# A change to a kernel

A Trainium2 kernel in raw Bass. Each change is traced through the code before it is run; then its result is given, and at the end why.

## The inputs

From the reference program:

~~~python
kernel_name = 'mk_gnn_preln_d4_gnn_r8_776d1c'
~~~

The reference program's inputs, by name, type and shape:

~~~text
x: float32 [12500, 128]
src: int32 [200000]
dst: int32 [200000]
edge_attr_128: float32 [200000, 128]
edge_attr_3: float32 [200000, 3]
edge_type_8: int32 [200000]
edge_weight: float32 [200000]
L0_gnn_bases: float32 [4, 128, 128]
L0_gnn_w_comp: float32 [8, 4]
L1_gnn_W_up0: float32 [32, 32]
L1_gnn_W_up1: float32 [32, 32]
L1_gnn_mlp_w0: float32 [8, 64]
L1_gnn_mlp_b0: float32 [64]
L1_gnn_mlp_w1: float32 [64, 64]
L1_gnn_mlp_b1: float32 [64]
L1_gnn_mlp_w2: float32 [64, 128]
L1_gnn_mlp_b2: float32 [128]
L1_gnn_W_out0: float32 [64, 32]
L1_gnn_W_out1: float32 [64, 32]
L2_gnn_Wl: float32 [128, 128]
L2_gnn_bl: float32 [128]
L2_gnn_W0: float32 [128, 128]
L2_gnn_b0: float32 [128]
L2_gnn_W2: float32 [128, 128]
L2_gnn_b2: float32 [128]
L2_gnn_gamma: float32 [128]
L2_gnn_beta: float32 [128]
L3_gnn_W1: float32 [128, 128]
L3_gnn_b1: float32 [128]
L3_gnn_W2: float32 [128, 128]
L3_gnn_b2: float32 [128]
~~~

## The kernel

This version passes the check below. Parts that the changes do not touch are left out, as marked.

~~~python
import concourse.bass as bass
from concourse import mybir
from contextlib import ExitStack
P = 128
NODES = 12500
EDGES = 200000
FEAT = 128
RELS = 8
BASES = 4
MUL = 32
CENTERS = 8
GT = 8
IG = 4
IT = GT * IG
ITS = -(-EDGES // (P * IT))
GROUPS = ITS * IG
TILES = GROUPS * GT
W = 80
UNITS = 25
UB = 4
UN = UB * P
NB = UB * UNITS
NP = NB * P
# ... lines 24 to 29 stand in the diff
X_PARTS = ((0, 24), (24, 52), (52, 76), (76, NB))
RES = dict(wup=128, woa=128, wob=128, ew=IG * 128, w1b=128, w2p=256, w2t=128, wlt=128,
           bl=128, gamma=128, beta=128, g1=128, g2=128, gb1=128, gb2=128,
           ident=128, mb0=1, mb1=1, cb0=1, ncen=1, rowm=3, rowno=1, eps=1)
# ... lines 34 to 40 left out
RES_AT, RES_N = offsets(RES)
EARLY_AT, EARLY_N = offsets(EARLY)
EARLY_FROM = 3072
def gnn_kernel(nc, x, src, dst, srcl, dstl, etype, eweight, radii, evec, rbf, resident, early, out):
# ... lines 45 to 51 left out
    ds = bass.ds
    tab0 = nc.dram_tensor("tab0", [NP * RELS, FEAT], fp32).ap()
    tabs = [tab0] + [nc.dram_tensor(f"tab{p}", [NP, FEAT], fp32).ap() for p in range(1, 5)]
# ... lines 55 to 61 left out
    accs = [nc.dram_tensor(f"acc{c}", [NP, FEAT], fp32).ap() for c in range(COPIES)]
    ctx = ExitStack()
    with ctx:
        def sb(name, shape, dt=fp32):
            return ctx.enter_context(nc.sbuf_tensor(name, shape, dt))
        def sem(name):
            return ctx.enter_context(nc.semaphore(name))
        X = sb("X", [P, NB, FEAT])
        A0 = sb("A0", [P, NP])
        A1 = sb("A1", [P, NP])
        WORK = sb("WORK", [P, 9568])
        R = sb("R", [P, RES_N])
# ... lines 74 to 85 left out
        BANK = [ctx.enter_context(nc.psum_tensor(f"BANK{b}", [P, 512], fp32)) for b in range(8)]
        def res(name, rows=P):
            a, b = RES_AT[name]
            return R[0:rows, a:b]
        def work(at, n, rows=P):
            return WORK[0:rows, at:at + n]
        def early_w(name, rows=P):
            a, b = EARLY_AT[name]
            return work(EARLY_FROM + a, b - a, rows)
# ... lines 95 to 100 left out
        emb = work(8448, 512)
# ... lines 102 to 111 left out
        dsts_i = work(4096, TILES).bitcast(i32)
        dpart_i = work(4096 + TILES, TILES).bitcast(i32)
        dst_bits = work(4096 + 2 * TILES, TILES).bitcast(bf16).rearrange("p (k n) -> p k n", k=2)
        rbf_t = A0[:, 0:2048].rearrange("p (s n) -> p s n", s=2)
        srow = A0[:, 2048:3072].bitcast(i16).rearrange("p (s n) -> p s n", s=2)
        drow = A0[:, 3072:4096].bitcast(i16).rearrange("p (s n) -> p s n", s=2)
        twin = A0[:, 4096:4352].rearrange("p (s f) -> p s f", s=2)
        pick = A0[:, 4352:6400].rearrange("p (s n) -> p s n", s=2)
        same = A0[:, 6400:8448].rearrange("p (s t e) -> p s t e", s=2, t=GT)
        hs2 = A0[:, 8448:9472].rearrange("p (s n) -> p s n", s=2)
# ... lines 122 to 128 stand in the diff
        trow = work(4096, 2 * UN).rearrange("p (s b f) -> p s b f", s=2, b=UB)
        stat = work(5120, 6 * NB).rearrange("p (b c) -> p b c", c=6)
        rstd = work(5720, NB)
        nmr = work(5820, NB)
        mean = work(5920, NB)
        var = work(6020, NB)
        dif = work(6120, NB)
# ... lines 136 to 143 left out
        dst_i = A0[:, 0:TILES].bitcast(i32)
        typ_i = A0[:, 2 * TILES:3 * TILES].bitcast(i32)
        idx_i = A0[:, 3 * TILES:4 * TILES].bitcast(i32)
# ... lines 147 to 154 left out
        dstl_i = A0[0:LIN, 4 * TILES:4 * TILES + 2048].bitcast(i32)
        srcl_i = A0[0:LIN, 4 * TILES + 2048:4 * TILES + 4096].bitcast(i32)
# ... lines 157 to 163 left out
        s_ewt, s_dsts = sem("s_ewt"), sem("s_dsts")
# ... lines 165 to 168 left out
        s_zero0 = [sem(f"s_zero0{p}") for p in range(5)]
# ... lines 170 to 188 left out
        emb_pad = sem("emb_pad")
# ... lines 190 to 193 left out
        zero_out = sem("zero_out")
        pick_ok, same_ok, rows_mm, m_cp, comb_mm, scat_ok = (
            sem(n) for n in ("pick_ok", "same_ok", "rows_mm", "m_cp", "comb_mm", "scat_ok"))
# ... lines 197 to 205 stand in the diff
        hrow_ok, turned, ht_ok, made, row_ok = (sem(n) for n in ("hrow_ok", "turned", "ht_ok", "made", "row_ok"))
        made0, row0_a, row0_v = sem("made0"), sem("row0_a"), sem("row0_v")
        normed, affine, keep_ok = sem("normed"), sem("affine"), sem("keep_ok")
# ... lines 209 to 211 left out
        credits = [(staged, 2), (projected, 2), (added, 2), (hrow_ok, 2), (turned, 2), (ht_ok, 2), (made, 2),
                   (row_ok, 2), (made0, UB + 1), (row0_a, 2), (row0_v, 2), (hist_mm, 1), (deg_ok, 1),
                   (h1_mm, 1), (h1_ok, 1), (h2_mm, 1), (h2_ok, 1), (w_mm, 1), (c_mm, 4), (c_ok, 2), (m_mm, 2),
                   (same0_ok, 2), (rows_mm, 4), (same_ok, 3), (m_cp, 2), (comb_mm, 4), (scat_ok, 2), (ring_free, IG - 1)]
# ... lines 216 to 221 stand in the diff
        def apart(eng):
            eng.sem_inc(carried, 1)
        def stored(k, s):
            tables = sum(UNITS // 2 + (s == (j + 1) % 2) for j in range(1, k))
            return 1 + (16 * (NB // 2 + tables) if k else 0)
        def slot(k, s):
# ... lines 228 to 238 stand in the diff
            turns = (UNITS - by) // 2
            with eng.Fori(0, turns) as i:
                for s in range(2):
                    first(2 * i + s + by, (s + by) % 2)
                    second(2 * i + s, s)
            for u in range(2 * turns, UNITS):
                if u + by < UNITS:
                    first(u + by, (u + by) % 2)
                second(u, u % 2)
        def units_before(k, stages):
            return UNITS * sum(1 for j in stages if j < k)
        SUMS = (1, 2, 3, 4, 5)
# ... lines 251 to 254 left out
        def _(sp):
            sp.dma_start(dst_i, dst).then_inc(s_dst, 16)
            sp.dma_start(work(EARLY_FROM, EARLY_N), early).then_inc(s_early, 16)
            for c, (lo, hi) in enumerate(X_PARTS):
                sp.dma_start(X[:, lo:hi, :], x[lo:hi].rearrange("b p f -> p b f")).then_inc(s_x[c], 16)
# ... lines 260 to 276 left out
            nr = rounds(sp)
            def store_rows(k, table):
                view = table.rearrange("(b p) f -> b p f", p=P)
                def store(u, s):
                    s = slot(k, s)
                    sp.wait_ge(row_ok, units_before(k, ROWS) + u + 3)
                    sp.dma_start(view[ds(UB * u, UB)].rearrange("b p f -> p b f"), trow[:, s]).then_inc(row_out[s], 16)
                each_unit(sp, store)
# ... lines 285 to 292 left out
            def index_pass(p):
                with sp.Fori(0, nr) as r:
                    with sp.Fori(0, ITS) as i:
                        n = r * ITS + i
                        for h in range(2):
                            load_indices(p, h, i, n)
                            for k in range(2 if p == 0 else 0):
                                g = 4 * n + 2 * h + k
                                sp.wait_ge(same0_ok, g + 1)
                                sp.dma_start(srow0[:, k], srow_d[ds(4 * i + 2 * h + k, 1), :].to_broadcast([P, GT * P]))\
# ... lines 303 to 318 left out
            sp.wait_ge(s_rows_out, 32)
            index_pass(0)
            sp.wait_ge(s_sidx, 1)
            sp.dma_start(sidx.rearrange("i p t -> p i t"), sidx_i.rearrange("p (i t) -> p i t", t=IT)).then_inc(s_sidx_out, 16)
# ... lines 323 to 328 stand in the diff
            apart(sp)
            with sp.Fori(0, nr) as r:
                with sp.Fori(0, ITS) as i:
                    n = r * ITS + i
                    load_indices(1, 0, i, n)
                    sp.wait_ge(h1_mm, 4 * n + 1)
                    sp.dma_start(emb[0:64, :], emb_d[ds(i, 1)].rearrange("a q n -> (a q) n")).then_inc(emb_in, 16)
                    for h in range(2):
                        if h == 1:
                            load_indices(1, 1, i, n)
                        sp.wait_ge(msg_ok[0], 8 * n + 4 * h + 4)
# ... lines 340 to 350 stand in the diff
            with sp.Fori(0, nr) as r:
                sp.wait_ge(moved[2], 2 * r + 1)
                apart(sp)
                with sp.Fori(0, ITS) as i:
                    n = r * ITS + i
                    for j in range(IG):
# ... lines 357 to 363 left out
                        apart(sp)
                        sp.wait_ge(same_ok, g + 2)
                        sp.dma_start(rbf_t[:, k], rbf[ds(4 * i + j, 1)].rearrange("a p n -> (a p) n")).then_inc(rbf_in[k], 16)
                        sp.dma_start(srow[:, k], srow_d[ds(4 * i + j, 1), :].to_broadcast([P, GT * P])).then_inc(rbf_in[k], 16)
                        sp.dma_start(drow[0:W, k], drow_d[ds(4 * i + j, 1), :].to_broadcast([W, GT * P])).then_inc(rbf_in[k], 16)
                        sp.dma_start(twin[0:W, k], tabs[2][ds(start, W), :]).then_inc(rbf_in[k], 16)
                        if k == 1:
                            sp.wait_ge(ring_free, 4 * n + 2 * h + 2)
                            sp.dma_start(IDX[:, h, :], sidx[ds(i, 1), :, 16 * h:16 * h + 16]
                                         .rearrange("a p t -> (a p) t")).then_inc(idx_in[h], 16)
            for c in range(COPIES):
# ... lines 375 to 387 stand in the diff
            index_pass(4)
            store_rows(5, out)
            for s in range(2):
                sp.wait_ge(row_out[s], stored(6, s))
        @block.gpsimd
        def _(pool):
# ... lines 394 to 397 left out
            nr = rounds(pool)
            pool.wait_ge(s_idx0, 16)
            pool.wait_ge(s_rows_out, 32)
            pool.memset(A0[:, :], 0.0).then_inc(s_zero0[0], 1)
            def scatter_pass():
                def turn2(n, is_first):
                    for j in range(IG):
                        if j % 2 == 0:
                            pool.wait_ge(idx_in[j // 2], 16 * (2 * ITS * nr + n + 1))
                        for t in range(GT):
                            if t % 4 == 0:
                                pool.wait_ge(scat_ok, 2 * (4 * n + j) + t // 4 + 3)
                            c = t % COPIES
                            if not (is_first and j == 0 and t < COPIES):
                                pool.wait_ge(scat[c], 16 * (2 * (4 * n + j) + t // COPIES))
                            if t == COPIES - 1:
                                pool.sem_inc(ring_free, 1)
                            else:
                                apart(pool)
                            col = GT * (j % 2) + t
                            pool.indirect_dma_start(accs[c], bass.IndirectOffsetOnAxis(IDX[:, j // 2, col:col + 1], 0),
                                                    ring[:, j, t, :], None, compute_op=ALU.add).then_inc(scat[c], 16)
                with pool.Fori(0, nr) as r:
                    turn2(r * ITS, True)
                    with pool.Fori(0, ITS - 1) as i:
                        turn2(r * ITS + i + 1, False)
                    for c in range(COPIES):
                        pool.wait_ge(scat[c], 16 * 2 * GROUPS * (r + 1))
            for p in range(5):
# ... lines 427 to 433 stand in the diff
                    pool.memset(A0[:, :], 0.0).then_inc(s_zero0[3], 1)
                    continue
                with pool.Fori(0, nr) as r:
                    with pool.Fori(0, ITS) as i:
                        n = r * ITS + i
                        for j in range(IG):
                            if j % 2 == 0:
                                pool.wait_ge(idx_in[j // 2], 16 * (p * ITS * nr + n + 1))
# ... lines 442 to 445 left out
                            apart(pool)
                            for t in range(GT):
                                c = GT * (j % 2) + t
                                pool.indirect_dma_start(ring[:, j, t, :], None, tabs[p],
                                                        bass.IndirectOffsetOnAxis(IDX[:, j // 2, c:c + 1], 0))\
                                    .then_inc(rows_in[p][j], 16)
                if p == 0:
                    pool.wait_ge(acc_done[0], 2 + GROUPS * nr)
                    apart(pool)
                    pool.wait_ge(s_sidx_out, 16)
                    pool.memset(A1[:, :], 0.0).then_inc(s_zero1, 1)
                if p < 4:
                    pool.wait_ge(staged, 2 + units_before(p + 2, STAGED))
                    pool.memset(A0[:, :], 0.0).then_inc(s_zero0[p + 1], 1)
        @block.scalar
        def _(act):
            act.dma_start(R[:, :], resident).then_inc(s_res, 16)
            act.wait_ge(s_res, 16)
            def root(which):
                act.wait_ge(s_var, which + 1)
                nc.scalar.activation(rstd, var, ACT.Sqrt, bias=res("eps")).then_inc(s_sd, 1)
# ... lines 467 to 469 left out
            def stage_sums(k):
                halves = (A0, A1) if k == 2 else (A0,)
                def copy(u, s):
                    act.wait_ge(projected, units_before(k, SUMS) + u + 1)
                    for a, half in enumerate(halves):
                        last = nc.scalar.activation(stage[:, slot(k, s), a, :], half[:, ds(UN * u, UN)], ACT.Copy)
                    last.then_inc(staged, 1)
# ... lines 477 to 479 left out
            def h_rows(k, u, s):
                act.wait_ge(turned, units_before(k, HROWS) + u + 1)
                for b in range(UB):
                    at = ds(UB * u + b, 1)
                    last = nc.scalar.activation(hrow[:, turn_slot(k, s), b, :], X[:, at, :].rearrange("p b f -> p (b f)"), ACT.Relu,
                                                bias=nmr[:, at], scale=rstd[:, at])
                last.then_inc(hrow_ok, 1)
            def half_rows0(u, s):
                for b in range(UB):
                    act.wait_ge(made0, UB * u + b + UB + 2)
                    act.wait_ge(row_out[b % 2], stored(0, 0) + 16 * (UB // 2 * u + b // 2))
                    nc.scalar.activation(t0row[:, b % 2, 0:512], BANK[4 + 2 * (b % 2)][:, :], ACT.Copy).then_inc(row0_a, 1)
            ahead(act, 2, lambda u, s: h_rows(0, u, s), half_rows0)
            nr = rounds(act)
# ... lines 494 to 503 left out
            act.wait_ge(acc_done[0], 2 + GROUPS * nr)
# ... lines 505 to 507 left out
            def transposed_rows(k, which):
                act.wait_ge(s_norm, which + 1)
                def rows(u, s):
                    h_rows(k, u, s)
                    if k == 2:
                        act.wait_ge(hrow_ok, units_before(k, HROWS) + u + 3)
                        nc.scalar.activation(A1[:, ds(UN * u, UN)], hrow[:, turn_slot(k, s)].rearrange("p b f -> p (b f)"),
                                             ACT.Copy).then_inc(keep_ok, 1)
                each_unit(act, rows)
            transposed_rows(1, 1)
            with act.Fori(0, nr) as r:
                with act.Fori(0, ITS) as i:
                    for j in range(IG):
# ... lines 521 to 523 left out
                        nc.scalar.activation(h1, BANK[0][:, :], ACT.Silu, bias=res("mb0")).then_inc(h1_ok, 1)
                        act.wait_ge(h2_mm, g + 2)
                        act.wait_ge(w_mm, 2 * g + 1)
                        nc.scalar.activation(h2, BANK[1][:, :], ACT.Silu, bias=res("mb1")).then_inc(h2_ok, 1)
            act.wait_ge(acc_done[1], 2 + GROUPS * nr)
# ... lines 529 to 531 left out
            def silu2(m, s):
                act.wait_ge(c_mm, m + 5)
                act.wait_ge(m_mm, m + 1)
                nc.scalar.activation(hs2[:, s], BANK[s][:, :], ACT.Silu, bias=res("cb0")).then_inc(c_ok, 1)
            def copy_m(m, s):
                act.wait_ge(m_mm, m + 3)
                act.wait_ge(msg_ok[1], m + 7)
                nc.scalar.activation(mout[:, s], BANK[2 + s][:, :], ACT.Copy).then_inc(m_cp, 1)
            def copy_sums(n, j, m, s):
                act.wait_ge(comb_mm, m + 5)
                if s == 0:
# ... lines 543 to 549 stand in the diff
                def turn2(n, is_last):
                    for q in range(2 * IG):
                        if q + 1 < 2 * IG or not is_last:
                            silu2(8 * n + q + 1, (q + 1) % 2)
# ... lines 554 to 559 left out
                with act.Fori(0, ITS - 1) as i:
# ... lines 561 to 564 left out
            def own_norm(u, s):
                for b in range(UB):
                    c = UB * u + b
                    h = A1[:, ds(P * c, P)]
                    last = nc.scalar.activation(h, h, ACT.Identity, bias=nmr[:, ds(c, 1)], scale=rstd[:, ds(c, 1)])
                last.then_inc(normed, 1)
            each_unit(act, own_norm)
            root(4)
            act.wait_ge(s_norm, 5)
            def h_of_layer3(u, s):
                for b in range(UB):
                    c = UB * u + b
                    last = nc.scalar.activation(A1[:, ds(P * c, P)], X[:, ds(c, 1), :].rearrange("p b f -> p (b f)"),
                                                ACT.Relu, bias=nmr[:, ds(c, 1)], scale=rstd[:, ds(c, 1)])
                last.then_inc(normed, 1)
            each_unit(act, h_of_layer3)
            for p in (3, 4):
                act.wait_ge(acc_done[p], 2 + GROUPS * nr)
# ... lines 583 to 586 left out
        def _(v):
            done = [0]
            def step(ins):
                done[0] += 1
                ins.then_inc(chain, 1)
                v.wait_ge(chain, done[0])
# ... lines 593 to 604 left out
            v.tensor_reduce(dmax[:, 0:1], DREL[:, :], AX.X, ALU.max).then_inc(s_dmax, 1)
# ... lines 606 to 613 left out
            nr = rounds(v)
# ... lines 615 to 638 left out
            v.tensor_scalar(res("woa")[32:64, :], res("woa")[32:64, :], 3.0 ** -0.5, None, ALU.mult).then_inc(s_ew, 1)
            v.wait_ge(s_cmm, 1)
            v.tensor_copy(CW[:, :], BANK[7][:, 0:128]).then_inc(s_cok, 1)
            def finish_stats(which):
                v.wait_ge(stats, UNITS * (which + 1))
# ... lines 644 to 654 left out
            def row_stats(rows_of, b0):
                for b in range(UB):
                    at = ds(b0 + b, 1)
                    last = v.bn_stats(stat[:, at, :].rearrange("p b c -> p (b c)"), rows_of(b))
                last.then_inc(stats, 1)
# ... lines 660 to 668 left out
            v.tensor_tensor(dstl_s.rearrange("p (g n) -> p g n", g=2), lin,
                            low.unsqueeze(2).to_broadcast([LIN, 2, GT * P]), ALU.subtract).then_inc(s_rows16, 1)
# ... lines 671 to 676 left out
            def split_bits(ints, part, bits):
                step(v.tensor_scalar(part, ints, P - 1, None, ALU.bitwise_and))
                step(v.tensor_copy(bits[:, 0], part))
                step(v.tensor_scalar(part, ints, 7, None, ALU.logical_shift_right))
                step(v.tensor_copy(bits[:, 1], part))
            split_bits(srcs_i, part_i, src_bits)
            step(v.tensor_copy(beforeb, early_w("before")))
            finish_stats(0)
            def turned_rows(k, u, s):
                v.wait_ge(turned, units_before(k, HROWS) + u + 3)
                if k == 0:
                    v.wait_ge(made0, UB * u + 1)
                else:
                    v.wait_ge(made, units_before(k, (1, 2)) + u + 1)
                s = turn_slot(k, s)
                v.tensor_copy(hT[:, s].rearrange("p b f -> p (b f)"), BANK[2 + s][:, :]).then_inc(ht_ok, 1)
            def half_rows0(u, s):
                for b in range(UB):
                    v.wait_ge(made0, UB * u + b + UB + 2)
                    v.wait_ge(row_out[b % 2], stored(0, 0) + 16 * (UB // 2 * u + b // 2))
                    v.tensor_copy(t0row[:, b % 2, 512:1024], BANK[5 + 2 * (b % 2)][:, :]).then_inc(row0_v, 1)
            ahead(v, 1, lambda u, s: turned_rows(0, u, s), half_rows0)
            v.wait_ge(s_ewt, 16)
            def begin_edges(i, n):
# ... lines 701 to 703 left out
                v.tensor_reduce(vlen, vsq, AX.X, ALU.add).then_inc(y_step, 1)
# ... lines 705 to 709 left out
            def finish_edges(i, n):
                v.wait_ge(root_ok, n + 1)
                v.tensor_scalar(vlen, vlen, 1e-12, None, ALU.add).then_inc(y_step, 1)
# ... lines 713 to 736 left out
            def accumulate(p, i, j, g):
# ... lines 738 to 744 left out
                v.tensor_tensor(part, part, BANK[4 + j % 2][:, 0:W], ALU.add).then_inc(acc_done[p], 1)
            def move_windows(p, r):
                v.wait_ge(sel_ready[p], GROUPS * (r + 1))
                v.tensor_scalar(DREL[:, :], DREL[:, :], float(W), None, ALU.subtract).then_inc(moved[p], 1)
                v.tensor_scalar(ADDR[:, :], ADDR[:, :], float(W), float(ADDR_MAX), ALU.add, ALU.min).then_inc(moved[p], 1)
            def reset_windows(p):
                v.wait_ge(moved[p], 2 * nr + 1)
                step(v.tensor_scalar(DREL[:, :], DREL[:, :], NRW[:, 0:1], None, ALU.add))
                step(v.tensor_copy(ADDR[:, :], ADDR0[:, :]))
            def plain_pass(p):
# ... lines 755 to 757 left out
                v.wait_ge(s_zero0[p], 1)
                with v.Fori(0, nr) as r:
# ... lines 760 to 768 left out
                    with v.Fori(0, ITS) as i:
                        n = r * ITS + i
                        for j in range(IG):
# ... lines 772 to 776 left out
                            if p in COUNTED:
# ... lines 778 to 780 left out
                                for k, (at, wide) in enumerate(((0, P), (P, NB))):
                                    last = v.tensor_tensor(oh[:, :, at:at + wide],
# ... lines 783 to 785 left out
                                last.then_inc(oh_ready, 1)
                            if p == 0:
                                v.wait_ge(srow0_in[j % 2], 16 * (2 * n + j // 2 + 1))
                                for t in range(GT):
                                    tile = GT * (4 * i + j) + t
                                    last = v.scalar_tensor_tensor(
# ... lines 792 to 794 left out
                                last.then_inc(same0_ok, 1)
                            select(p, i, j, g)
                            if p in COUNTED:
                                v.wait_ge(hist_mm, c + 2)
                                v.wait_ge(deg_ok, c + 1)
                                v.tensor_tensor(deg, deg, BANK[6][:, 0:NB], ALU.add).then_inc(deg_ok, 1)
# ... lines 801 to 805 left out
            def sums(k, add):
                def unit(u, s):
                    v.wait_ge(projected, units_before(k, SUMS) + u + 3)
                    add(u, slot(k, s))
                each_unit(v, unit)
            def add_to(k, rows, scale):
                def add(u, s):
                    some = rows[:, ds(UB * u, UB), :]
                    v.scalar_tensor_tensor(out=some, in0=BANK[s][:, :].rearrange("p (b f) -> p b f", b=UB), scalar=scale,
                                           in1=some, op0=ALU.mult, op1=ALU.add).then_inc(added, 1)
                    v.wait_ge(added, units_before(k, SUMS) + u + 3)
                    row_stats(lambda b: rows[:, ds(UB * u + b, 1), :].rearrange("p b f -> p (b f)"), UB * u)
                return add
            plain_pass(0)
            def clip_degrees(k):
                v.wait_ge(deg_ok, (k + 1) * (GROUPS * nr) + 1)
# ... lines 822 to 825 left out
            v.wait_ge(same0_ok, GROUPS * nr + 2)
# ... lines 827 to 829 left out
            v.tensor_tensor(sidx_i, sidx_f, srcs_i, ALU.add).then_inc(s_sidx, 1)
# ... lines 831 to 834 left out
            A1r = A1[:, :].rearrange("p (b f) -> p b f", f=FEAT)
            def table_rows(k):
                def made_rows(u, s):
                    v.wait_ge(made, units_before(k, (1, 2)) + u + 3)
# ... lines 839 to 849 left out
            def messages1(i, j, s, m):
                h, t0 = j // 2, GT * (j % 2) + 4 * s
                w4 = BANK[2 + s][:, :].rearrange("p (t k m) -> p t k m", t=4, k=4)
                rows = ring[:, j, 4 * s:4 * s + 4, :]
# ... lines 854 to 865 left out
                v.tensor_tensor(ubuf, m2[:, :, 0], m2[:, :, 1], ALU.add).then_inc(s_u, 1)
                v.tensor_tensor(M[:, :, 0:32], w4[:, :, 0], sc, ALU.mult)
                v.wait_ge(s_u, 2 * m + 1)
                v.tensor_tensor(ubuf, ubuf, m2[:, :, 2], ALU.add).then_inc(s_u, 1)
# ... lines 870 to 873 left out
                v.tensor_tensor(m2, vv, w4[:, :, 2].unsqueeze(2).to_broadcast([P, 4, 3, 32]), ALU.mult).then_inc(msg_ok[0], 1)
            for s in range(2):
                v.wait_ge(row_out[s], stored(2, s))
            v.memset(emb[64:128, :], 0.0).then_inc(emb_pad, 1)
            v.wait_ge(s_zero0[1], 1)
            v.wait_ge(s_zero1, 1)
            with v.Fori(0, nr) as r:
                v.wait_ge(moved[1], 2 * r + 1)
                apart(v)
# ... lines 883 to 895 left out
                with v.Fori(0, ITS - 1) as i:
                    turn1(i + 1, False)
                accumulate(1, ITS - 1, IG - 1, (r + 1) * GROUPS - 1)
                move_windows(1, r)
            reset_windows(1)
# ... lines 901 to 910 stand in the diff
                v.wait_ge(rows_mm, 2 * g + 2)
                v.tensor_scalar(pick[0:W, j % 2], drow[0:W, j % 2], NODE[0:W, 0:1], None, ALU.is_equal).then_inc(pick_ok, 1)
            def same_source(n, j):
                g = 4 * n + j
# ... lines 915 to 917 left out
                for t in range(GT):
                    c = GT * j + t
                    last = v.tensor_scalar(same[:, j % 2, t, :], srow[:, j % 2, P * t:P * t + P], srcc[:, c:c + 1], None,
                                           ALU.is_equal)
                last.then_inc(same_ok, 1)
            with v.Fori(0, nr) as r:
                v.wait_ge(moved[2], 2 * r + 1)
                apart(v)
                def turn2(n, is_last):
                    for j in range(IG):
                        after = (n, j + 1) if j + 1 < IG else (n + 1, 0)
                        more = j + 1 < IG or not is_last
                        for s in range(2):
# ... lines 931 to 936 left out
                            v.tensor_tensor(msg2[:, s].rearrange("p t f -> p (t f)"), mout[:, s], BANK[4 + s][:, :],
# ... lines 938 to 943 left out
                with v.Fori(0, ITS - 1) as i:
                    turn2(n0 + i, False)
                turn2(n0 + ITS - 1, True)
                v.wait_ge(pick_ok, GROUPS * (r + 1))
                v.tensor_scalar(NODE[:, :], NODE[:, :], float(W), None, ALU.add).then_inc(moved[2], 1)
# ... lines 949 to 956 stand in the diff
                some = X[:, ds(UB * u, UB), :]
                v.wait_ge(normed, u + 1)
                v.tensor_tensor(tmp, A1r[:, ds(UB * u, UB), :], res("gamma").unsqueeze(1).to_broadcast([P, UB, FEAT]),
                                ALU.mult).then_inc(affine, 1)
                v.wait_ge(affine, 2 * u + 1)
                v.tensor_tensor(some, some, tmp, ALU.add).then_inc(affine, 1)
                v.wait_ge(affine, 2 * u + 2)
                row_stats(lambda b: x_block(UB * u + b), UB * u)
            each_unit(v, add_layer2)
            finish_stats(4)
            def rows3(u, s):
                used = 8 * (u - s)
                s = slot(3, s)
                v.wait_ge(normed, UNITS + u + 1)
                v.wait_ge(row_out[s], stored(3, s) + used)
                v.tensor_tensor(trow[:, s], A1r[:, ds(UB * u, UB), :],
                                DEG[:, 0, ds(UB * u, UB)].unsqueeze(2).to_broadcast([P, UB, FEAT]), ALU.mult)\
                 .then_inc(row_ok, 1)
            each_unit(v, rows3)
            def conv_rows(k, bias):
                def rows(u, s):
                    used = 8 * (u - s)
                    s = slot(k, s)
                    t = hT[:, s]
                    v.wait_ge(projected, units_before(k, SUMS) + u + 3)
                    v.tensor_tensor(t, BANK[s][:, :].rearrange("p (b f) -> p b f", b=UB),
                                    DEG[:, 1, ds(UB * u, UB)].unsqueeze(2).to_broadcast([P, UB, FEAT]), ALU.mult)\
                     .then_inc(added, 1)
                    v.wait_ge(added, units_before(k, SUMS) + u + 3)
                    v.tensor_tensor(t, t, res(bias).unsqueeze(1).to_broadcast([P, UB, FEAT]), ALU.add).then_inc(fin, 1)
# ... lines 987 to 994 left out
                    else:
                        v.wait_ge(fin, 2 * UNITS + u + 1)
                        v.wait_ge(row_out[s], stored(k, s) + used)
                        v.scalar_tensor_tensor(out=trow[:, s], in0=t, scalar=0.0, in1=X[:, ds(UB * u, UB), :],
                                               op0=ALU.max, op1=ALU.add).then_inc(row_ok, 1)
# ... lines 1000 to 1008 left out
        def _(pe):
            mm = nc.tensor.matmul
            ident = res("ident")
            pe.wait_ge(s_early, 16)
            mm(BANK[7][:, 0:128], early_w("w0"), early_w("w0t"), start=True, stop=True).then_inc(s_cmm, 1)
            nr = rounds(pe)
            pe.wait_ge(s_res, 16)
            pe.wait_ge(s_cok, 1)
            def turn(k, u, s):
# ... lines 1018 to 1021 left out
                for b in range(UB):
                    last = nc.tensor.transpose(BANK[2 + s][:, 128 * b:128 * b + 128], hrow[:, s, b, :], ident)
                last.then_inc(turned, 1)
            def relations(u, s):
                pe.wait_ge(ht_ok, u + 3)
                for b in range(UB):
# ... lines 1028 to 1030 left out
                    mm(BANK[k][:, :], hT[:, s, b, :], wall[:, 0:512], start=True, stop=True)
                    mm(BANK[k + 1][:, :], hT[:, s, b, :], wall[:, 512:1024], start=True, stop=True).then_inc(made0, 1)
            ahead(pe, 1, lambda u, s: turn(0, u, s), relations)
            pe.wait_ge(row0_a, NB + 2)
            pe.wait_ge(row0_v, NB + 2)
            def plain_pass(p):
                with pe.Fori(0, nr) as r:
                    with pe.Fori(0, ITS) as i:
                        n = r * ITS + i
                        for j in range(IG):
                            g = 4 * n + j
                            if p in COUNTED:
                                c = COUNTED.index(p) * GROUPS * nr + g
                                pe.wait_ge(oh_ready, c + 1)
                                pe.wait_ge(deg_ok, c + 1)
                                for t in range(GT):
                                    last = mm(BANK[6][:, 0:NB], oh[:, t, 0:P], oh[:, t, P:P + NB],
                                              start=(t == 0), stop=(t == GT - 1))
                                last.then_inc(hist_mm, 1)
# ... lines 1050 to 1052 left out
                            for t in range(GT):
                                last = mm(BANK[4 + j % 2][:, 0:W], ring[:, j, t, :], sel[:, j % 2, t, :],
                                          start=(t == 0), stop=(t == GT - 1))
# ... lines 1056 to 1070 stand in the diff
                        half = stage[:, s, 0, P * b:P * b + P]
                        if k == 1:
                            last = nc.tensor.transpose(to, half, ident)
                        elif k == 2:
                            mm(to, half, res("woa"), start=True, stop=False)
                            last = mm(to, stage[:, s, 1, P * b:P * b + P], res("wob"), start=False, stop=True)
                        else:
                            last = mm(to, half, res("g1" if k == 4 else "g2"), start=True, stop=True)
                    last.then_inc(projected, 1)
                each_unit(pe, unit)
            def table(k, weights):
                def product(u, s):
                    pe.wait_ge(ht_ok, units_before(k, HROWS) + u + 3)
                    pe.wait_ge(row_ok, units_before(k, ROWS) + u + 1)
                    for b in range(UB):
                        last = mm(BANK[4 + slot(k, s)][:, P * b:P * b + P], hT[:, turn_slot(k, s), b, :], weights,
                                  start=True, stop=True)
                    last.then_inc(made, 1)
                ahead(pe, 1, lambda u, s: turn(k, u, s), product)
            plain_pass(0)
            project(1)
            table(1, res("wup"))
            def first_hidden(n, j):
# ... lines 1094 to 1097 left out
                mm(BANK[0][:, :], res("ew")[:, 128 * j:128 * j + 128], emb, start=True, stop=True).then_inc(h1_mm, 1)
            def second_hidden(g):
                pe.wait_ge(h1_ok, g + 2)
                pe.wait_ge(h2_ok, g + 1)
                mm(BANK[1][:, :], res("w1b"), h1, start=True, stop=True).then_inc(h2_mm, 1)
            def bias_mm(to, k):
                return mm(to, ONES[:, :], B2S[:, k, :], start=False, stop=True)
            def weights1(g, s):
# ... lines 1106 to 1109 left out
                for t in range(4):
                    to = BANK[2 + s][:, 128 * t:128 * t + 128]
                    mm(to, h2[:, 128 * t:128 * t + 128], res("w2p")[:, 128 * s:128 * s + 128], start=True, stop=False)
                    last = bias_mm(to, 0)
                last.then_inc(w_mm, 1)
            def sums1(j, g, s):
# ... lines 1116 to 1120 left out
                for a in range(2):
                    for t in range(4):
                        last = mm(BANK[4 + 2 * a + j % 2][:, 0:W], msg1[:, s, t, 128 * a:128 * a + 128],
                                  sel[:, j % 2, 4 * s + t, :], start=(s == 0 and t == 0), stop=(s == 1 and t == 3))
                last.then_inc(aggs[1], 1)
            pe.wait_ge(emb_pad, 1)
# ... lines 1127 to 1150 left out
            def inner2(n, q):
# ... lines 1152 to 1155 left out
                mm(BANK[s][:, :], CW[:, :], rbf_t[:, j % 2, 512 * s:512 * s + 512], start=True, stop=True).then_inc(c_mm, 1)
            def outer2(n, q):
# ... lines 1158 to 1160 left out
                for t in range(4):
                    to = BANK[2 + s][:, 128 * t:128 * t + 128]
                    mm(to, hs2[:, s, 128 * t:128 * t + 128], res("w2t"), start=True, stop=False)
                    last = bias_mm(to, 1)
                last.then_inc(m_mm, 1)
            def rows2(n, q):
# ... lines 1167 to 1170 left out
                for t in range(4):
                    last = mm(BANK[4 + s][:, 128 * t:128 * t + 128], pick[:, j % 2, 128 * (4 * s + t):128 * (4 * s + t + 1)],
                              twin[:, j % 2, :], start=True, stop=True)
                last.then_inc(rows_mm, 1)
            def equal2(n, q):
# ... lines 1176 to 1180 left out
                for t in range(4):
                    last = mm(BANK[6 + s][:, 128 * t:128 * t + 128], same[:, j % 2, 4 * s + t, :], msg2[:, s, t, :],
                              start=True, stop=True)
                last.then_inc(comb_mm, 1)
            with pe.Fori(0, nr) as r:
# ... lines 1186 to 1197 left out
                n0 = r * ITS
                inner2(n0, 0)
                rows2(n0, 0)
# ... lines 1201 to 1207 stand in the diff
            project(5)
def _laid_out(inputs):
    import numpy as np
    a = {k: np.asarray(v) for k, v in inputs.items()}
    slots = TILES * P
    def edges(array, fill):
        full = np.full((slots,) + array.shape[1:], fill, array.dtype)
        full[:EDGES] = array
        return full.reshape((TILES, P) + array.shape[1:])
    x = np.zeros((NB, P, FEAT), np.float32)
    x.reshape(NP, FEAT)[:NODES] = a["x"]
# ... lines 1219 to 1228 left out
    rbf = edges(a["edge_attr_128"], 0).reshape(GROUPS, GT * P, FEAT).transpose(0, 2, 1)
    res = np.zeros((P, RES_N), np.float32)
    early = np.zeros((P, EARLY_N), np.float32)
    def put(name, value, rows=slice(None)):
        lo, hi = RES_AT[name]
        res[rows, lo:hi] = value
# ... lines 1235 to 1301 left out
~~~

## The check

Each version is built for the chip and then run in the instruction-level simulator with its race detector on. The run must end, and the outputs must be finite and agree with the reference within bounds. A version can fail by a data race, a semaphore race, a deadlock, NaN or inf, wrong values, a read of memory that it has not written, or a refusal by the build. The simulator fills memory that was never written with NaN and refuses most reads of bytes that still belong to an earlier tile.

## Change 1, to the kernel above

~~~diff
--- before.py
+++ after.py
@@ -24,6 +24,7 @@
 KV = -(-NP // W)
 ADDR_MAX = NP - W
 EPS = 1e-5
+PARTS = 4
 COPIES = 4
 SPARE = NP - P
 LIN = GROUPS // 2
@@ -122,7 +123,7 @@
         mout = A0[:, 9472:10496].rearrange("p (s n) -> p s n", s=2)
         msg2 = A0[:, 10496:11520].rearrange("p (s t f) -> p s t f", s=2, t=4)
         srcc = A0[:, 11520:11552].bitcast(i32)
-        parts = A0[:, 0:2 * COPIES * UN].rearrange("p (s c n) -> p s c n", s=2, c=COPIES)
+        parts = A0[:, 0:PARTS * COPIES * UN].rearrange("p (s c n) -> p s c n", s=PARTS, c=COPIES)
         stage = work(0, 4 * UN).rearrange("p (s a n) -> p s a n", s=2, a=2)
         hrow = work(2048, 2 * UN).rearrange("p (s b f) -> p s b f", s=2, b=UB)
         hT = work(3072, 2 * UN).rearrange("p (s b f) -> p s b f", s=2, b=UB)
@@ -197,9 +198,10 @@
         scat = [sem(f"scat{c}") for c in range(COPIES)]
         ring_free = sem("ring_free")
         srcc_in = [sem(f"srcc_in{h}") for h in range(2)]
-        part_in = [sem(f"part_in{s}") for s in range(2)]
+        part_in = [sem(f"part_in{s}") for s in range(PARTS)]
         msg_ok = [sem(f"msg_ok{p}") for p in range(2)]
         rbf_in = [sem(f"rbf_in{s}") for s in range(2)]
+        pair_ok = sem("pair_ok")
         c_mm, c_ok, m_mm = sem("c_mm"), sem("c_ok"), sem("m_mm")
         staged, projected, added, stats = (sem(n) for n in ("staged", "projected", "added", "stats"))
         s_var, s_sd, s_norm = sem("s_var"), sem("s_sd"), sem("s_norm")
@@ -216,6 +218,8 @@
         credits += [(s, 1) for s in moved + row_out + [y_out, emb_out, emb_ok]]
         credits += [(s, 4) for s in aggs.values()] + [(s, 2) for s in acc_done.values()] + [(s, 8) for s in msg_ok]
         block = ctx.enter_context(nc.Block())
+        def zeroed(nr):
+            return 16 * COPIES * (ITS * nr + 1)
         def rounds(eng):
             eng.wait_ge(s_nr, 1)
             return eng.value_load(NRI[0:1, 0:1], min_val=1, max_val=KV + 1)
@@ -228,11 +232,12 @@
             return (s + k + 1) % 2
         def turn_slot(k, s):
             return (s + k) % 2
-        def each_unit(eng, body):
-            with eng.Fori(0, UNITS // 2) as i:
-                for s in range(2):
-                    body(2 * i + s, s)
-            body(UNITS - 1, 0)
+        def each_unit(eng, body, slots=2):
+            with eng.Fori(0, UNITS // slots) as i:
+                for s in range(slots):
+                    body(slots * i + s, s)
+            for s in range(UNITS % slots):
+                body(UNITS - UNITS % slots + s, s)
         def ahead(eng, by, first, second):
             for u in range(by):
                 first(u, u % 2)
@@ -323,6 +328,11 @@
             store_rows(1, tabs[1])
             for s in range(2):
                 sp.wait_ge(row_out[s], stored(2, s))
+            def zero_sums(i):
+                for acc in accs:
+                    sp.dma_start(acc.rearrange("(i q n) f -> i q (n f)", i=ITS + 1, q=64)[ds(i, 1)]
+                                 .rearrange("a q n -> (a q) n"), emb[64:128, :]).then_inc(zero_out, 16)
+            sp.wait_ge(emb_pad, 1)
             sp.wait_ge(y_out, 16 * ITS * nr + 1)
             apart(sp)
             sp.wait_ge(emb_out, 16 * ITS * nr + 1)
@@ -340,11 +350,10 @@
                         sp.dma_start(ybuf[:, h].rearrange("p t c -> p (t c)"),
                                      y_d[ds(i, 1), :, 48 * h:48 * h + 48].rearrange("a p t -> (a p) t"))\
                           .then_inc(y_in[h], 16)
+                    zero_sums(i)
+            zero_sums(ITS)
+            store_rows(2, tabs[2])
             sp.wait_ge(s_zero0[2], 1)
-            for acc in accs:
-                sp.dma_start(acc.rearrange("(p b) f -> p (b f)", p=P), A0[:, :]).then_inc(zero_out, 16)
-            store_rows(2, tabs[2])
-            sp.wait_ge(zero_out, 16 * COPIES)
             for s in range(2):
                 sp.wait_ge(row_out[s], stored(3, s))
             sp.dma_start(dsts_i, dst).then_inc(s_dsts, 16)
@@ -375,13 +384,12 @@
                 sp.wait_ge(scat[c], 16 * 2 * GROUPS * nr)
                 apart(sp)
             def load_parts(u, s):
-                s = slot(3, s)
-                sp.wait_ge(projected, units_before(3, SUMS) + u + 1)
+                sp.wait_ge(added, units_before(3, SUMS) + u + 3 - PARTS)
                 for c, acc in enumerate(accs):
                     sp.dma_start(parts[:, s, c, :].rearrange("p (b f) -> p b f", b=UB),
                                  acc.rearrange("(b p) f -> b p f", p=P)[ds(UB * u, UB)]
                                  .rearrange("b p f -> p b f")).then_inc(part_in[s], 16)
-            each_unit(sp, load_parts)
+            each_unit(sp, load_parts, PARTS)
             store_rows(3, tabs[3])
             index_pass(3)
             store_rows(4, tabs[4])
@@ -427,7 +435,8 @@
                 for s in range(2):
                     pool.wait_ge(row_out[s], stored(p + 1, s))
                 if p == 2:
-                    pool.wait_ge(zero_out, 16 * COPIES)
+                    pool.wait_ge(zero_out, zeroed(nr))
+                    apart(pool)
                     pool.wait_ge(s_sidx_out, 16)
                     scatter_pass()
                     pool.wait_ge(projected, 2 + units_before(4, SUMS))
@@ -543,7 +552,7 @@
                     act.wait_ge(ring_free, 4 * n + j + 1)
                 nc.scalar.activation(ring[:, j, 4 * s:4 * s + 4, :].rearrange("p t f -> p (t f)"), BANK[6 + s][:, :],
                                      ACT.Copy).then_inc(scat_ok, 1)
-            act.wait_ge(zero_out, 16 * COPIES)
+            act.wait_ge(s_zero0[2], 1)
             for s in range(2):
                 act.wait_ge(row_out[s], stored(3, s))
             with act.Fori(0, nr) as r:
@@ -901,10 +910,7 @@
             sums(2, add_to(2, X, 1.0 / (8.0 * 16.0)))
             finish_stats(2)
             table_rows(2)
-            step(v.tensor_tensor(X[:, :, :], X[:, :, :], res("beta").unsqueeze(1).to_broadcast([P, NB, FEAT]), ALU.add))
-            v.wait_ge(s_dsts, 16)
-            split_bits(dsts_i, dpart_i, dst_bits)
-            v.wait_ge(zero_out, 16 * COPIES)
+            v.wait_ge(s_zero0[2], 1)
             def pick_rows(n, j):
                 g = 4 * n + j
                 v.wait_ge(rbf_in[j % 2], 64 * (2 * n + j // 2 + 1))
@@ -949,8 +955,27 @@
                 v.tensor_scalar(ADDR[:, :], ADDR[:, :], float(W), float(ADDR_MAX), ALU.add, ALU.min).then_inc(moved[2], 1)
             v.wait_ge(moved[2], 2 * nr + 1)
             step(v.tensor_copy(ADDR[:, :], ADDR0[:, :]))
+            v.wait_ge(s_dsts, 16)
+            v.wait_ge(zero_out, zeroed(nr))
+            apart(v)
+            split_bits(dsts_i, dpart_i, dst_bits)
             v.wait_ge(keep_ok, UNITS)
-            sums(3, add_to(3, A1r, 1.0))
+            def add_layer2_sums(u, s):
+                ub = units_before(3, SUMS) + u
+                rows, x_rows = A1r[:, ds(UB * u, UB), :], X[:, ds(UB * u, UB), :]
+                tmp = hT[:, s % 2]
+                v.wait_ge(part_in[s], 16 * COPIES // PARTS * (u - s + PARTS))
+                v.tensor_tensor(tmp.rearrange("p b f -> p (b f)"), parts[:, s, 2, :], parts[:, s, 3, :], ALU.add)\
+                 .then_inc(pair_ok, 1)
+                v.tensor_tensor(x_rows, x_rows, res("beta").unsqueeze(1).to_broadcast([P, UB, FEAT]), ALU.add)
+                v.wait_ge(pair_ok, 2 * u + 1)
+                v.tensor_tensor(rows, rows, tmp, ALU.add).then_inc(pair_ok, 1)
+                v.wait_ge(pair_ok, 2 * u + 2)
+                v.wait_ge(projected, ub + 3)
+                v.tensor_tensor(rows, rows, BANK[s % 2][:, :].rearrange("p (b f) -> p b f", b=UB), ALU.add).then_inc(added, 1)
+                v.wait_ge(added, ub + 3)
+                row_stats(lambda b: A1r[:, ds(UB * u + b, 1), :].rearrange("p b f -> p (b f)"), UB * u)
+            each_unit(v, add_layer2_sums, PARTS)
             finish_stats(3)
             def add_layer2(u, s):
                 tmp = hT[:, s]
@@ -1056,15 +1081,8 @@
                             last.then_inc(aggs[p], 1)
             def project(k):
                 def unit(u, s):
-                    loaded = 8 * COPIES * (u - s + 2)
                     s = slot(k, s)
                     pe.wait_ge(added, units_before(k, SUMS) + u + 1)
-                    if k == 3:
-                        pe.wait_ge(part_in[s], loaded)
-                        for c in range(COPIES):
-                            last = mm(BANK[s][:, :], ident, parts[:, s, c, :], start=(c == 0), stop=(c == COPIES - 1))
-                        last.then_inc(projected, 1)
-                        return
                     pe.wait_ge(staged, units_before(k, STAGED) + u + 3)
                     for b in range(UB):
                         to = BANK[s][:, P * b:P * b + P]
@@ -1201,7 +1219,12 @@
                 with pe.Fori(0, ITS - 1) as i:
                     turn2(n0 + i, False)
                 turn2(n0 + ITS - 1, True)
-            project(3)
+            def add_parts(u, s):
+                pe.wait_ge(added, units_before(3, SUMS) + u + 1)
+                pe.wait_ge(part_in[s], 16 * COPIES // PARTS * (u - s + PARTS))
+                mm(BANK[s % 2][:, :], ident, parts[:, s, 0, :], start=True, stop=False)
+                mm(BANK[s % 2][:, :], ident, parts[:, s, 1, :], start=False, stop=True).then_inc(projected, 1)
+            each_unit(pe, add_parts, PARTS)
             plain_pass(3)
             project(4)
             plain_pass(4)
~~~

### Trace

1. Hunks in order.
 - `PARTS = 4`; `parts` grows from 2 to 4 slots of A0, so 4*4*512 = 8192 columns.
 - `part_in` becomes four semaphores; `pair_ok` is new, without a visible credit.
 - `zeroed(nr)`; `each_unit` takes `slots`.
 - SP: `zero_sums(i)` zeroes `accs` from `emb[64:128]` inside pass 1, and once more with ITS. The zeroing from A0 goes, and `store_rows(2)` now precedes `wait_ge(s_zero0[2], 1)`.
 - SP `load_parts` waits on `added`.
 - Pool, ACT and DVE waits on `zero_out` change; the beta add and `split_bits` move.
 - DVE `add_layer2_sums` and PE `add_parts` replace `sums(3, ...)` and `project(3)`.

2. Sizes. TILES: P*IT = 4096, ITS = ceil(200000/4096) = 49, GROUPS = 196, TILES = 1568. NB = 100, NP = 12800. A0 has 12800 columns, and `parts` ends at 8192, inside it. WORK has 9568 columns, and `emb` = 8448..8960.

3. Does the zeroing shape cover `accs`? `"(i q n) f -> i q (n f)"` with i = 50, q = 64: 12800/3200 = 4 rows n, so n f = 512. One slice is [64, 512], equal to `emb[64:128, :]`. 50 slices cover all 12800 rows. The DRAM side is `(a q) n` with a = 1, legal.

4. Who writes `emb[64:128]`? `v.memset(emb[64:128, :], 0.0).then_inc(emb_pad, 1)`. SP adds `sp.wait_ge(emb_pad, 1)`, as PE does. emb_in writes only `emb[0:64, :]`. Does something rewrite rows 64..128 before the DMA reads end? `trow` is 4096..5120, `hT` 3072..4096, `stat` 5120..5720, up to `dif` 6220: none reaches 8448. In pass 2 the names `dsts_i` (4096), `dpart_i` (5664) and `dst_bits` (7232..8800) matter: `4096 + 2 * TILES` = 7232, plus 1568 = 8800. That overlaps `emb` at 8448..8800 on all partitions. `dst_bits` is written by `split_bits`, now after `v.wait_ge(zero_out, zeroed(nr))`, so the zeroing reads are complete first.

5. Does emb_pad, with initial credit, meet 1 exactly? PE waits with the same value 1 and no credit is printed for emb_pad, so the count is 0 then 1. The memset follows DVE waits on row_out, `stored(2, s)`; SP waits on the same values before it. No cycle: none of those stores waits for `emb_pad`.

6. zeroed(nr) = 16*4*(49*nr + 1). Per r and i, 4 DMAs of 16 give 64*49*nr, and `zero_sums(ITS)` gives 64 more. Equal. nr is taken at run time in each engine by `rounds`; DVE uses `nr = rounds(v)`, Pool `nr = rounds(pool)`. For nr > 1 the slices are rewritten with zeros. Are two DMA writes of the same acc bytes, from r and r+1, ordered? SP issues them on one queue without waiting on zero_out; the Trainium skill states that two DMAs through one engine are not ordered. The same-slice writes sit 49 turns apart. Between them SP waits on compute of later groups, yet nothing waits on `zero_out`. So could a race detector report write-write on `accs`? nr is the number of rounds for window coverage, and the value comes from data: `min_val=1, max_val=KV + 1`. `dmax` decides it. With sorted dst per lane chains and W = 80, a group spans 1024 edges of about 16 per node, about 64 nodes: a window of 80 suggests nr = 1 on typical inputs, but a spread above 80 makes 2.

7. Is nr 1? EDGES/NODES = 16, so 1024 sorted edges cover 64 nodes plus ends; with random uniform destinations the count fluctuates: sd of edges per 64 nodes is 32, which is 2 nodes. 80 is a margin of about 7 sd, so nr = 1 is likely if dst is sorted or uniform. The padding slots (49*4096 = 200704, 704 extra) have fill not shown. With nr = 1 each slice is written once. The value itself is decided by omitted lines.

8. Semaphore magnitude: 16*4*50 = 3200 at nr = 1, modest, below `scat` waits of 16*2*196 = 6272.

9. zero_out as a wait with unordered increments: all increments come from SP DMAs, and Pool and DVE wait for the total, so no partial subset can meet it. `zero_out` had credit 0 earlier with value 64; if a credit existed in left-out lines the old wait would have had an offset, so none does.

10. Removed waits. ACT's `act.wait_ge(zero_out, ...)` guarded its A0 writes (`hs2`, `mout`) against the A0-source DMAs. Those DMAs are gone; now the A0 writers need only Pool's memset, `s_zero0[2]`, which Pool issues in the p == 1 tail: `pool.wait_ge(staged, 2 + units_before(3, STAGED))` then `memset ... s_zero0[2]`. ACT and DVE both wait for 1; SP also waits before loads into A0. PE's reads follow those loads. Pool's own `scatter_pass` comes after the zero_out wait. `ring` writes by ACT do not depend on zero_out.

11. SP order now: `store_rows(2)` then `s_zero0[2]`, then row_out waits, then `dsts_i` load into work(4096..5664), over `trow`, `stat` and `rstd`, after `row_out` at stored(3). `rstd`/`nmr` readers: ACT's transposed_rows(2) ended through the made/row_ok chain, since the last `row_ok` follows `made`, `ht_ok`, `turned`, `hrow_ok`; `stat` is read by DVE in `finish_stats(2)`, before its `row_ok`. Unchanged from before.

12. The moved `split_bits` and statistics. Formerly it ran before pass 2; now after it, and then `add_layer2_sums` writes `stat` at 5120..5720 and `tmp = hT` at 3072..4096. `dsts_i` occupies 4096..5664, so `stat` overlaps it, as `dpart_i` 5664..7232 overlaps rstd..dif. `step` drains each op in `split_bits`, so its reads end before stat is written. Does `dst_bits` survive until its readers? Only `dst_bits` (7232..8800) is consumed in a counted pass. Pass 2 has no `emb` writer. Does any pass-2 tile overlie 4096..8800? The omitted names at 95..111 hide `IDX`-like tiles, but pass 2 formerly ran with `dst_bits` live there, so holding `dsts_i` live longer matters only for tiles at 4096..5664. The printed pass-2 tiles `srow, drow, twin, pick, same, hs2, mout, msg2, srcc` are in A0. `ring`, `sel`, `B2S` and `ubuf` are unprinted.

13. `add_parts`/`load_parts` counts. Credits: `(added, 2)`. Base B = units_before(3) = 50. Load u waits added ≥ 50+u−1. Units 0..1 of k=2 gave B+2 = 52, so u = 0..3 pass at once (49..52). u = 4 needs 53: unit 0 done. The slot u%4 = 0 was read by DVE pair and PE; `added` for u comes after `projected` for u, which follows PE's reads; DVE's own pair read precedes in-order and is waited through `pair_ok`. Closed.
 part_in[s]: each load adds 64; expected 16*4/4*(u−s+4) = 16*(u−s+4): u = 0 gives 64, u = 4 gives 128, u = 24 gives 16*28 = 448 = 7 loads. Correct. Remainder: 25 % 4 = 1, body(24, 0).

14. First load into `parts` (A0): pass 2 A0 readers must end and Pool's scatters must finish; `sp.wait_ge(scat[c], 16 * 2 * GROUPS * nr)` covers the accumulators. But DMA writes to A0 0..8192 now reach `pick` 4352..6400 and `same` 6400..8448, formerly only 0..4096. 
 Scatter completion implies every `scat_ok`, hence every `comb_mm`, hence PE's reads of `same` and the earlier `pick` products. `hs2` starts at 8448, outside `parts`.

15. PSUM for `add_parts`. PE unit u needs added ≥ 50+u+1: u = 0 needs 51, held; u = 2 needs 53, so DVE has read unit 0 out of bank 0. Banks alternate, and for u = 24 the earlier bank-0 unit is 22, required by added ≥ 75 = 52+23. DVE waits `projected` ≥ ub+3, i.e. 53 for unit 0, which PE's first stop matmul gives. The start=True/False pair accumulates two of the four copies; DVE adds the other two. The sum is complete, and each DVE add has at most one PSUM input.

16. Chains on DVE. `pair_ok` goes 1, 2, then 3, 4; the `tmp` reuse two units later follows waited reads. The beta add on X has no semaphore, but X is next touched by `add_layer2`, after further DVE ops and waits.

17. Who overwrites `parts` after the last unit? Pool's p == 2 branch: `pool.wait_ge(projected, 2 + units_before(4, SUMS))`, directly followed by `pool.memset(A0[:, :], 0.0).then_inc(s_zero0[3], 1)`. The wait value is 2 + 75 = 77. This was enough while PE alone read `parts`: PE's last `projected` implied all four copies were read. Now DVE reads copies 2 and 3 itself: `parts[:, s, 2, :], parts[:, s, 3, :]`.

18. Does `projected` = 77 imply DVE's last pair read? PE unit 24 waits only `added` ≥ 75 (units 0..22 done) and `part_in[0]` ≥ 448, neither of which DVE's unit 23 or 24 reads feed. Unit 24's load waits `added` ≥ 50+24−1 = 73 (units 0..20 done), so it lands early. When DVE signals unit 22, it still has the `row_stats` of 22 and all of unit 23 before the pair add of unit 24. Meanwhile PE does two short matmuls per unit, raises `projected` to 77, and Pool begins clearing A0. DVE then reads columns 1024..2048 (slot 0, copies 2 and 3) for unit 24, and 7168..8192 (slot 3) for unit 23. No semaphore from DVE (`added` or `pair_ok`) is awaited by Pool there.

19. Could the order arise otherwise? Engines have separate streams, and Pool's preceding waits (`scat`, `zero_out`) are all older. The read of `parts` by DVE and the Pool write of the same SBUF bytes are unordered. If the memset lands first, two copies of the last units are lost too, which would also give wrong sums.

20. Ranking. The Pool memset against DVE's last `parts` reads is unordered on every run, whatever nr is. The repeated zeroing of `accs` for nr > 1 is possible only. The spaces, counts and banks hold. The forecast is a data race reported on A0, before any comparison of values.

Verdict before the run: it fails with a data race (chance of passing: 6 in 100).

### Result

The version failed with a data race.

~~~text
RaceCondition: Single-core race (core 0)
WRITE(A0) without proper synchronization with prior op READ(A0) which is DVE instruction #9898, but this WRITE is only synchronized with DVE instructions through #9893.
Prior Instruction I-6779 : DVE TensorTensor wait:S[part_in3]>=R[DVE_tmp_6511] out=[dt.float32@WORK_set+3584:[[9568, 128], [1, 512]]] in=[dt.float32@A0_set+7168:[[12800, 128], [1, 512]], dt.float32@A0_set+7680:[[12800, 128], [1, 512]]] op=AluOpType.add  update:S[pair_ok]++1
Current Instruction I-1656 :  PL Memset wait:S[projected]>=77 out=[dt.float32@A0_set:[[12800, 128], [1, 12800]]] mode=Const constant=0  update:S[s_zero03]++1
~~~

## Trying a fix

Step 18 found this. The prior read is `part_in3`, columns 7168 and 7680, so unit 23; instruction #9893 plus four `bn_stats` precedes #9898, matching unit 22's `added`. Pool must await DVE's last unit: `added` at 2 + 75 = 77, which also follows PE's last `projected`.

~~~diff
--- before.py
+++ after.py
@@ -440,5 +440,5 @@
                     pool.wait_ge(s_sidx_out, 16)
                     scatter_pass()
-                    pool.wait_ge(projected, 2 + units_before(4, SUMS))
+                    pool.wait_ge(added, 2 + units_before(4, SUMS))
                     pool.memset(A0[:, :], 0.0).then_inc(s_zero0[3], 1)
                     continue
~~~

DVE signals `added` for unit 24 only after waiting for `pair_ok` and `projected` at 77, so both engines' reads of `parts` precede the memset. With credit 2 and 75 units, 77 is reachable without Pool; the next `added` increments follow DVE's own wait for 77. The remaining risk is a later fault hidden by this one, such as the moved `split_bits` against an unprinted tile. A pass is likely. Chance of passing: 85 in 100.

The patched version passed the check.

The run confirms that the wait on `added` orders the memset after DVE's reads; no chip ran the patched version. It cures the fault. The memset now also waits for unit 24's later adds, which is more than the fault needs: a wait for 49 on `pair_ok` beside the old wait would cover the reads of `parts`. The passing run includes the zeroing inside pass 1 and the moved `split_bits`, but no run tested either alone.

## Why change 1 failed

The rule, from the code and the Trainium skill, is that engines run independently unless a semaphore orders them. Before the change, PE alone read `parts`, so its last `projected` covered every read. On a chip (not run) an early memset could make the sums wrong. The skill's shared-port lock does not help: DVE's add has two SBUF inputs and contends only with a GpSimd instruction that reads SBUF; a memset only writes.

The trace in hindsight. The forecast was right, and steps 17 and 18 decided it.

Step 13 is false in "Units 0..1 of k=2 gave B+2 = 52": 52 is the credit of 2 plus the 50 units of k=1 and k=2. Its conclusions hold. Step 11 is false in putting the `dsts_i` load over `rstd`: `dsts_i` ends at 4096 + 1568 = 5664 and `rstd` starts at 5720, so of the three tiles step 11 names it covers `trow` and most of `stat`.

Steps 6 and 7 left repeated zeroing of `accs` for nr > 1 open. The patched version keeps those lines; nr rests on left-out lines and step 7's estimate is a guess, so the result does not settle that case. Step 7 is also too wide in "if dst is sorted or uniform": its estimate starts from sorted edges, so it does not cover a `dst` that is uniform but unsorted. Step 12 rested partly on left-out tiles. The pass of the patched version supports the counts, in the simulator only.

To carry over. When part of a buffer's reading moves from one engine to another, recheck every later overwrite of that buffer: a wait on the old reader's semaphore may no longer cover the new reader's last units.
